# Re-banking the PSUM buffers of the last phase's expert pipeline, with matching PE waits and a tidy-up of the final load-and-add step

A Trainium2 kernel in raw Bass, reviewed for correctness before it was run.

## The reference

~~~python
import numpy as np
import jax
import jax.numpy as jnp
def _softmax(x, axis=-1):
    return jax.nn.softmax(x, axis=axis)
def _gelu(x):
    return jax.nn.gelu(x, approximate=True)
def _silu(x):
    return jax.nn.silu(x)
def _sigmoid(x):
    return jax.nn.sigmoid(x)
def _layernorm(x, axis=-1, eps=1e-05):
    m = jnp.mean(x, axis=axis, keepdims=True)
    v = jnp.var(x, axis=axis, keepdims=True)
    return (x - m) / jnp.sqrt(v + eps)
def _scatter_add(tgt, idx, src, axis=0):
    return tgt.at[idx].add(src)
def _segment_sum(src, seg, n):
    return jax.ops.segment_sum(src, seg, n)
kernel_name = 'mk_seq_preln_d2_jaxref_r4_c1d18b'
def setup_inputs(seed: int=0):
    np.random.seed(seed)
    _w = jnp.asarray
    def _L0_attn_setup():
        import jax, jax.numpy as jnp
        import numpy as np
        B, T, C, H = (2, 512, 256, 16)
        D = C // H
        def _alibi_slopes(n_heads):
            return 2.0 ** (-(8.0 / n_heads) * jnp.arange(1, n_heads + 1, dtype=jnp.float32))
        key = jax.random.key(seed)
        k1, k2, k3 = jax.random.split(key, 3)
        return {'x': jax.random.normal(k1, (B, T, C), dtype=jnp.float32), 'w_attn': jax.random.normal(k2, (C, 3 * C), dtype=jnp.float32) * 0.02, 'b_attn': jnp.zeros((3 * C,), dtype=jnp.float32), 'w_proj': jax.random.normal(k3, (C, C), dtype=jnp.float32) * 0.02, 'b_proj': jnp.zeros((C,), dtype=jnp.float32)}
    _L0_attn_in = _L0_attn_setup()
    def _L0_ffn_setup():
        import jax, jax.numpy as jnp
        import numpy as np
        B, S, D, H, E = (4, 512, 256, 16, 4)
        key = jax.random.key(seed)
        ks = jax.random.split(key, 8)
        w = lambda k, shape: jax.random.normal(k, shape, jnp.float32) * 0.02
        return {'x': jax.random.normal(ks[0], (B, S, D), jnp.float32), 'router_w': w(ks[1], (D, E)), 'router_b': jnp.zeros((E,), jnp.float32), 'wq': w(ks[2], (E, D, D)), 'bq': jnp.zeros((E, D), jnp.float32), 'wk': w(ks[3], (E, D, D)), 'bk': jnp.zeros((E, D), jnp.float32), 'wv': w(ks[4], (E, D, D)), 'bv': jnp.zeros((E, D), jnp.float32), 'wo': w(ks[5], (E, D, D)), 'bo': jnp.zeros((E, D), jnp.float32)}
    _L0_ffn_in = _L0_ffn_setup()
    def _L1_attn_setup():
        import jax, jax.numpy as jnp
        import numpy as np
        D_MODEL = 256
        N_HEADS = 16
        D_K = D_MODEL // N_HEADS
        THETA = 10000.0
        def _rope(x, pos):
            half = D_K // 2
            inv_freq = THETA ** (-jnp.arange(0, half, dtype=jnp.float32) * 2.0 / D_K)
            ang = pos[:, None].astype(jnp.float32) * inv_freq[None, :]
            cos, sin = (jnp.cos(ang), jnp.sin(ang))
            x1, x2 = (x[..., 0::2], x[..., 1::2])
            r1 = x1 * cos - x2 * sin
            r2 = x1 * sin + x2 * cos
            out = jnp.stack([r1, r2], axis=-1).reshape(x.shape)
            return out
        key = jax.random.key(seed)
        ks = jax.random.split(key, 5)
        b, s = (4, 512)
        sc = 1.0 / np.sqrt(D_MODEL)
        return {'x': jax.random.normal(ks[0], (b, s, D_MODEL), dtype=jnp.float32), 'Wq': jax.random.normal(ks[1], (D_MODEL, D_MODEL), dtype=jnp.float32) * sc, 'Wk': jax.random.normal(ks[2], (D_MODEL, D_MODEL), dtype=jnp.float32) * sc, 'Wv': jax.random.normal(ks[3], (D_MODEL, D_MODEL), dtype=jnp.float32) * sc, 'Wo': jax.random.normal(ks[4], (D_MODEL, D_MODEL), dtype=jnp.float32) * sc}
    _L1_attn_in = _L1_attn_setup()
    def _L1_ffn_setup():
        import jax, jax.numpy as jnp
        import numpy as np
        TOP_K = 8
        CAPACITY = 128
        def _silu(x):
            return x * jax.nn.sigmoid(x)
        key = jax.random.key(seed)
        ks = jax.random.split(key, 7)
        B, S, H, E, I, Is = (2, 256, 256, 64, 128, 512)
        s = 0.05
        return {'hidden_states': jax.random.normal(ks[0], (B, S, H), jnp.float32), 'gate_w': jax.random.normal(ks[1], (H, E), jnp.float32) * s, 'shared_gate_w': jax.random.normal(ks[2], (H, 1), jnp.float32) * s, 'shared_gate_up_w': jax.random.normal(ks[3], (H, 2 * Is), jnp.float32) * s, 'shared_down_w': jax.random.normal(ks[4], (Is, H), jnp.float32) * s, 'expert_gate_up_w': jax.random.normal(ks[5], (E, H, 2 * I), jnp.float32) * s, 'expert_down_w': jax.random.normal(ks[6], (E, I, H), jnp.float32) * s}
    _L1_ffn_in = _L1_ffn_setup()
    _d = {'L0_attn_x': _L0_attn_in['x'], 'L0_attn_w_attn': _L0_attn_in['w_attn'], 'L0_attn_b_attn': _L0_attn_in['b_attn'], 'L0_attn_w_proj': _L0_attn_in['w_proj'], 'L0_attn_b_proj': _L0_attn_in['b_proj'], 'L0_ffn_router_w': _L0_ffn_in['router_w'], 'L0_ffn_router_b': _L0_ffn_in['router_b'], 'L0_ffn_wq': _L0_ffn_in['wq'], 'L0_ffn_bq': _L0_ffn_in['bq'], 'L0_ffn_wk': _L0_ffn_in['wk'], 'L0_ffn_bk': _L0_ffn_in['bk'], 'L0_ffn_wv': _L0_ffn_in['wv'], 'L0_ffn_bv': _L0_ffn_in['bv'], 'L0_ffn_wo': _L0_ffn_in['wo'], 'L0_ffn_bo': _L0_ffn_in['bo'], 'L1_attn_Wq': _L1_attn_in['Wq'], 'L1_attn_Wk': _L1_attn_in['Wk'], 'L1_attn_Wv': _L1_attn_in['Wv'], 'L1_attn_Wo': _L1_attn_in['Wo'], 'L1_ffn_gate_w': _L1_ffn_in['gate_w'], 'L1_ffn_shared_gate_w': _L1_ffn_in['shared_gate_w'], 'L1_ffn_shared_gate_up_w': _L1_ffn_in['shared_gate_up_w'], 'L1_ffn_shared_down_w': _L1_ffn_in['shared_down_w'], 'L1_ffn_expert_gate_up_w': _L1_ffn_in['expert_gate_up_w'], 'L1_ffn_expert_down_w': _L1_ffn_in['expert_down_w']}
    _x0 = _d['L0_attn_x']
    _d['L0_attn_x'] = jax.random.normal(jax.random.fold_in(jax.random.key(seed), 1), (4, 1024, 256), dtype=_x0.dtype)
    del _x0
    return _d
def reference(L0_attn_x, L0_attn_w_attn, L0_attn_b_attn, L0_attn_w_proj, L0_attn_b_proj, L0_ffn_router_w, L0_ffn_router_b, L0_ffn_wq, L0_ffn_bq, L0_ffn_wk, L0_ffn_bk, L0_ffn_wv, L0_ffn_bv, L0_ffn_wo, L0_ffn_bo, L1_attn_Wq, L1_attn_Wk, L1_attn_Wv, L1_attn_Wo, L1_ffn_gate_w, L1_ffn_shared_gate_w, L1_ffn_shared_gate_up_w, L1_ffn_shared_down_w, L1_ffn_expert_gate_up_w, L1_ffn_expert_down_w):
    def _L0_attn_ref(x, w_attn, b_attn, w_proj, b_proj):
        import jax, jax.numpy as jnp
        import numpy as np
        B, T, C, H = (2, 512, 256, 16)
        D = C // H
        def _alibi_slopes(n_heads):
            return 2.0 ** (-(8.0 / n_heads) * jnp.arange(1, n_heads + 1, dtype=jnp.float32))
        b, t, c = x.shape
        qkv = (x @ w_attn + b_attn).reshape(b, t, 3, H, D).transpose(2, 0, 3, 1, 4)
        q, k, v = (qkv[0], qkv[1], qkv[2])
        scores = jnp.einsum('bhtd,bhsd->bhts', q, k) / jnp.sqrt(jnp.float32(D))
        slopes = _alibi_slopes(H)
        pos = jnp.arange(t, dtype=scores.dtype)
        scores = scores + slopes[None, :, None, None] * pos[None, None, None, :]
        causal = jnp.tril(jnp.ones((t, t), dtype=bool))
        scores = jnp.where(causal[None, None], scores, -jnp.inf)
        attn = jax.nn.softmax(scores, axis=-1)
        y = jnp.einsum('bhts,bhsd->bhtd', attn, v)
        y = y.transpose(0, 2, 1, 3).reshape(b, t, c)
        return y @ w_proj + b_proj
    def _L0_ffn_ref(x, router_w, router_b, wq, bq, wk, bk, wv, bv, wo, bo):
        import jax, jax.numpy as jnp
        import numpy as np
        B, S, D, H, E = (4, 512, 256, 16, 4)
        b, s, d = x.shape
        e_total = router_w.shape[-1]
        h = H
        hd = d // h
        sm_scale = 0.5
        logits = x @ router_w + router_b
        probs = jax.nn.softmax(logits, axis=-1)
        _, top2 = jax.lax.top_k(probs, 2)
        out = jnp.zeros_like(x)
        bidx = jnp.arange(b)[:, None]
        for e in range(e_total):
            member = (top2 == e).any(-1)
            w_tok = jnp.where(member, probs[..., e], 0.0)
            order = jnp.argsort((~member).astype(jnp.int32), axis=-1, stable=True)
            xg = jnp.take_along_axis(x, order[..., None], axis=1)
            validg = jnp.take_along_axis(member, order, axis=1)
            wg = jnp.take_along_axis(w_tok, order, axis=1)
            q = (xg @ wq[e] + bq[e]).reshape(b, s, h, hd)
            k = (xg @ wk[e] + bk[e]).reshape(b, s, h, hd)
            v = (xg @ wv[e] + bv[e]).reshape(b, s, h, hd)
            att = jnp.einsum('bqhd,bkhd->bhqk', q, k) * sm_scale
            att = jnp.where(validg[:, None, None, :], att, -1000000000.0)
            att = jax.nn.softmax(att, axis=-1)
            y = jnp.einsum('bhqk,bkhd->bqhd', att, v).reshape(b, s, d)
            y = y @ wo[e] + bo[e]
            out = out.at[bidx, order].add(wg[..., None] * y)
        return out
    def _L1_attn_ref(x, Wq, Wk, Wv, Wo):
        import jax, jax.numpy as jnp
        import numpy as np
        D_MODEL = 256
        N_HEADS = 16
        D_K = D_MODEL // N_HEADS
        THETA = 10000.0
        def _rope(x, pos):
            half = D_K // 2
            inv_freq = THETA ** (-jnp.arange(0, half, dtype=jnp.float32) * 2.0 / D_K)
            ang = pos[:, None].astype(jnp.float32) * inv_freq[None, :]
            cos, sin = (jnp.cos(ang), jnp.sin(ang))
            x1, x2 = (x[..., 0::2], x[..., 1::2])
            r1 = x1 * cos - x2 * sin
            r2 = x1 * sin + x2 * cos
            out = jnp.stack([r1, r2], axis=-1).reshape(x.shape)
            return out
        b, s, _ = x.shape
        pos = jnp.arange(s)
        def split_heads(t):
            return t.reshape(b, s, N_HEADS, D_K).transpose(0, 2, 1, 3).reshape(b * N_HEADS, s, D_K)
        q = split_heads(x @ Wq.T)
        k = split_heads(x @ Wk.T)
        v = split_heads(x @ Wv.T)
        q = _rope(q, pos)
        k = _rope(k, pos)
        score = jnp.einsum('bqd,bkd->bqk', q, k)
        causal = jnp.tril(jnp.ones((s, s), dtype=bool))
        score = jnp.where(causal[None], score, -jnp.inf)
        attn = jax.nn.softmax(score / jnp.sqrt(jnp.float32(D_K)), axis=-1)
        out = jnp.einsum('bqk,bkd->bqd', attn, v)
        out = out.reshape(b, N_HEADS, s, D_K).transpose(0, 2, 1, 3).reshape(b, s, D_MODEL)
        return out @ Wo.T
    def _L1_ffn_ref(hidden_states, gate_w, shared_gate_w, shared_gate_up_w, shared_down_w, expert_gate_up_w, expert_down_w):
        import jax, jax.numpy as jnp
        import numpy as np
        TOP_K = 8
        CAPACITY = 128
        def _silu(x):
            return x * jax.nn.sigmoid(x)
        B, S, H = hidden_states.shape
        x = hidden_states.reshape(-1, H)
        T = x.shape[0]
        E = gate_w.shape[1]
        Is = shared_gate_up_w.shape[1] // 2
        I = expert_gate_up_w.shape[2] // 2
        gu = x @ shared_gate_up_w
        shared = _silu(gu[:, :Is]) * gu[:, Is:] @ shared_down_w
        shared = shared * jax.nn.sigmoid(x @ shared_gate_w)
        logits = x @ gate_w
        probs = jax.nn.softmax(logits.astype(jnp.float32), axis=-1)
        w, idx = jax.lax.top_k(probs, TOP_K)
        w = (w / jnp.sum(w, axis=-1, keepdims=True)).astype(x.dtype)
        e_flat = idx.reshape(-1)
        w_flat = w.reshape(-1)
        A = e_flat.shape[0]
        tok = jnp.arange(A) // TOP_K
        onehot = jax.nn.one_hot(e_flat, E, dtype=jnp.int32)
        pos = jnp.take_along_axis(jnp.cumsum(onehot, axis=0) - 1, e_flat[:, None], axis=1)[:, 0]
        slot = jnp.minimum(pos, CAPACITY)
        buf = jnp.zeros((E, CAPACITY + 1, H), x.dtype).at[e_flat, slot].set(x[tok])
        gu_e = jnp.einsum('ech,ehf->ecf', buf, expert_gate_up_w)
        act = _silu(gu_e[..., :I]) * gu_e[..., I:]
        out_e = jnp.einsum('eci,eih->ech', act, expert_down_w)
        y = out_e[e_flat, slot] * w_flat[:, None]
        y = jnp.where((pos < CAPACITY)[:, None], y, jnp.zeros_like(y))
        y = y.reshape(T, TOP_K, H).sum(axis=1)
        return (y + shared).reshape(B, S, H)
    x = L0_attn_x
    x = x + _L0_attn_ref(_layernorm(x, axis=-1), L0_attn_w_attn, L0_attn_b_attn, L0_attn_w_proj, L0_attn_b_proj)
    x = x + _L0_ffn_ref(_layernorm(x, axis=-1), L0_ffn_router_w, L0_ffn_router_b, L0_ffn_wq, L0_ffn_bq, L0_ffn_wk, L0_ffn_bk, L0_ffn_wv, L0_ffn_bv, L0_ffn_wo, L0_ffn_bo)
    x = x + _L1_attn_ref(_layernorm(x, axis=-1), L1_attn_Wq, L1_attn_Wk, L1_attn_Wv, L1_attn_Wo)
    x = x + _L1_ffn_ref(_layernorm(x, axis=-1), L1_ffn_gate_w, L1_ffn_shared_gate_w, L1_ffn_shared_gate_up_w, L1_ffn_shared_down_w, L1_ffn_expert_gate_up_w, L1_ffn_expert_down_w)
    return x
_drawn_inputs = setup_inputs
def setup_inputs(seed=0):
    import zlib
    import numpy as np
    out = dict(_drawn_inputs(seed))
    spreads = {'L0_attn_b_attn': (0.0, 0.1),
     'L0_attn_b_proj': (0.0, 0.1),
     'L0_ffn_router_b': (0.0, 0.661),
     'L0_ffn_bq': (0.0, 0.8),
     'L0_ffn_bk': (0.0, 0.8),
     'L0_ffn_bv': (0.0, 0.444),
     'L0_ffn_bo': (0.0, 0.1)}
    factors = {'L0_ffn_wq': 8.0, 'L0_ffn_wk': 8.0, 'L0_ffn_wv': 6.811, 'L0_ffn_wo': 3.067}
    for name, (base, spread) in spreads.items():
        noise = np.random.default_rng([zlib.crc32(name.encode()), seed]).standard_normal(out[name].shape)
        drawn = base * np.exp(spread * noise) if base else spread * noise
        out[name] = jnp.asarray(drawn.astype(out[name].dtype))
    for name, factor in factors.items():
        out[name] = (out[name] * factor).astype(out[name].dtype)
    return out
~~~

## The kernel before

This version failed with a data race:

~~~text
PsumBankConflict: PSUM bank conflict (core 0): Activation READ(PSUM) and the earlier PE WRITE(PSUM) both use PSUM bank 4, partitions 0-31, and nothing orders them: the earlier instruction is PE instruction #15852 and engine Activation is only synchronized with PE instructions through #15842. Two engines may not access one 2048-byte PSUM bank within the same 32-partition quadrant at the same time, reads included and whether or not their bytes overlap (here partitions 0-127 on PE and 0-127 on Activation): the bank is one single-ported RAM per partition and the hardware does not arbitrate. On trn2 the NEFF runs to completion and NRT reports TRAINIUM_NC_ERROR_TYPE_PSUM_COLLISION (NRT_EXEC_COMPLETED_WITH_ERR, code 1004), a colliding read can return corrupted data and a colliding Activation or DVE write is mostly dropped; measured for every pairing of a PE write, an Activation read or write and a DVE read or write in one block, clean across quadrants and across banks. Order the two with a semaphore wait, or put them on different banks. (neuron-cc's scheduler fences such pairs, in a pass concourse does not run; Tile serializes the accesses to each PSUM bank.)
Prior Instruction I-18455 :  PE Matmult out=[dt.float32@PSUM_set+2432:[[4096, 128], [1, 128]]] in=[dt.float32@ident_set:[[128, 128], [1, 128]], dt.float32@P_set+448:[[6144, 128], [1, 128]]] start_tensor_calc=True stop_tensor_calc=True is_transpose=True tile_size=(128, 128) tile_position=(0, 0)  update:S[ex_turn]++1
[cut]
~~~

Parts that the change does not touch are left out, as marked.

~~~python
from contextlib import ExitStack
import numpy as np
import concourse.bass as bass
from concourse import mybir
ALU = mybir.AluOpType
ACT = mybir.ActivationFunctionType
AX = mybir.AxisListType
F32 = mybir.dt.float32
BF16 = mybir.dt.bfloat16
I32 = mybir.dt.int32
B, T, C, H, D = 4, 1024, 256, 16, 16
NT = T // 128
E0 = 4
UROWS = 1152
E1, I1, IS, CAP = 64, 128, 512, 128
NTOK = B * T
EPS = 1e-5
NEG = -1e30
NP = 12
NR0 = 44
NR1 = 49
ENGINE_SEMS = ["pe_a", "pe_s", "pe_v", "act_a", "act_p", "act_o", "act_x", "dve_a", "dve_x", "pool_x",
               "pool_r"]
DMA_SEMS = (["x_in", "res_in", "x1_out", "x2_out", "sc", "xw_out", "wt_out", "mask_in", "wo_in", "next_in",
             "yg_out", "gx0", "gx1", "setup", "xg_zero", "y_zero"]
            + [f"sp{w}{g}" for w in range(2) for g in range(4)] + [f"mrow{g}" for g in range(4)])
LAST_SEMS = ["sh_pe", "sh_act", "sh_dve", "ex_turn", "ex_xt", "ex_up", "ex_sig", "ex_mul", "ex_at", "ex_down",
             "ex_y", "list_in", "w_sh"] + [f"x3_in{b}" for b in range(B)] + [f"xn_in{b}" for b in range(B)] + [
             f"ew{i}" for i in range(5)] + [f"eg{i}" for i in range(6)] + ["add", "ye_in", "fin", "out_st"]
class Layer:
    def __init__(self, name, units, nt, causal, scale):
# ... lines 32 to 46 left out
PE_ACT = ("xt", "qp", "vp", "mt", "yt", "xu")
PE_DVE = ("s1", "nt", "op", "lg", "rm")
class Order:
# ... lines 50 to 58 left out
    def raises(self, kind, ix):
# ... lines 60 to 68 left out
        return {"s2": [("pe_s", 1), ("act_p", 1)], "pv": [("pe_v", 1)], "po": [("act_o", 1)],
# ... lines 70 to 75 left out
                "xw": [("xw_out", 16)], "wt": [("wt_out", 16)],
                "sp": [(f"sp{ix[1]}{2 * ix[2] + h}", 16) for h in range(2)] if kind == "sp" else None,
                "mr": [(f"mrow{ix[1]}", 16)] if kind == "mr" else None,
                "mk": [("mask_in", 64)], "wo": [("wo_in", 32)], "nx": [("next_in", 112)], "zx": [("xg_zero", 16)], "zy": [("y_zero", 16)], "yo": [("yg_out", 16)],
                }[kind]
    def add(self, *task):
        kind, ix = task[0], task[1:]
        self.tasks.append(task)
        for name, amount in self.raises(kind, ix):
            self.count[name] = self.count.get(name, 0) + amount
            self.value[name, task] = self.count[name]
        if kind in PE_ACT or kind in PE_DVE or kind == "qr":
            self.slot[task] = len(self.slots)
            self.slots.append(task)
# ... lines 90 to 94 left out
    def evacuated(self, task):
        u = self.slot[task]
        if u < 2:
            return None
        old = self.slots[u - 2]
        return ("act_a" if old[0] in PE_ACT else "dve_a",) + old
# ... lines 101 to 219 left out
def build(nc, d, out):
    ctx = ExitStack()
    with ctx:
        def sb(name, shape, dt=F32):
            return ctx.enter_context(nc.sbuf_tensor(name, shape, dt))
        def dram(name, shape, dt=F32):
            return nc.dram_tensor(name, shape, dt, kind="Internal").ap()
# ... lines 227 to 250 left out
        RTB = sb("RTB", [128, B, NT, 4])
# ... lines 252 to 258 left out
        M = sb("M", [128, 2, 2, NT, 4])
        RD = sb("RD", [128, 4, 4])
# ... lines 261 to 265 left out
        QK = sb("QK", [128, 2, 2, 4, T])
        VA = sb("VA", [128, 2, NT, H, 17])
        P = sb("P", [128, NP, 512])
        XF = sb("XF", [128, NT, C])
        XT = sb("XT", [128, 2, T])
        XR = sb("XR", [128, NT, C])
        NR = sb("NR", [128, NT, C])
        YT = sb("YT", [128, 2, T])
        QF = sb("QF", [128, 2, T])
        ON = sb("ON", [128, NT, C])
        OT = sb("OT", [128, 2, 512])
        W = sb("W", [128, 6, 2, C])
        COS = sb("COS", [128, T])
        SIN = sb("SIN", [128, T])
        ROWS = sb("ROWS", [128, T])
        GX = sb("GX", [128, 2, 2, C])
        RT = sb("RT", [128, 2, 512])
        MR, BV, BO = ROWS[0:4, :], ROWS[32:33, 0:C], ROWS[64:65, 0:C]
        PSUM = ctx.enter_context(nc.psum_tensor("PSUM", [128, 8, 512], F32))
        SLOT = [PSUM[:, 2 * i:2 * i + 2, :] for i in range(2)]
        SCORE = [PSUM[:, 4 + i, :] for i in range(3)]
        PO = PSUM[:, 7, :]
        S = {k: ctx.enter_context(nc.semaphore(k)) for k in ENGINE_SEMS + DMA_SEMS}
        L = {k: ctx.enter_context(nc.semaphore(k)) for k in LAST_SEMS}
        arrived, cleared, left, released = [ctx.enter_context(nc.semaphore(f"bar{i}")) for i in range(4)]
# ... lines 291 to 301 left out
        def attention_pe(e, O, ly):
# ... lines 303 to 306 left out
            for task in O.tasks:
# ... lines 308 to 336 left out
                elif kind == "vp":
# ... lines 338 to 340 left out
                    for x, t in enumerate(ly.tiles(c)):
                        if not l1:
                            e.matmul(f[:, 256 * x:256 * x + 256], ones[32:33, :], BV, start=True, stop=False)
                        for k in range(2):
                            mm = e.matmul(f[:, 256 * x:256 * x + 256], XT[:, k, 128 * t:128 * t + 128],
                                          W[:, 2, k, :], start=(k == 0 and l1), stop=(k == 1))
                    mm.then_inc(S["pe_a"], 1)
                elif kind == "s1":
# ... lines 349 to 355 left out
                    for x in range(2):
                        r = 64 * pr + 32 * x
                        mm = e.matmul(s[:, x, 0:k1 - k0], QK[r:r + 31, par, 0, g, 128 * qt:128 * qt + 128],
                                      QK[r:r + 31, par, 1, g, k0:k1], start=True, stop=not diag,
                                      skip_group_check=diag)
                    if diag:
                        for x in range(2):
                            mm = e.matmul(s[:, x, k1 - k0 - 128:k1 - k0], identb[:, :], maskA[:, :],
                                          start=False, stop=True, skip_group_check=True)
                    mm.then_inc(S["pe_a"], 1)
                elif kind == "mt":
# ... lines 367 to 371 left out
                    for t in range(ly.nt):
                        mm = e.matmul(flat(s)[0:4, 128 * t:128 * t + 128], M[:, g % 2, 0, t, :], ident[:, :],
                                      start=True, stop=True)
                    mm.then_inc(S["pe_a"], 1)
                elif kind == "s2":
# ... lines 377 to 384 left out
                    mm = e.matmul(o[:, 0:q1 - q0], QK[32 * j:32 * j + 32, par, 1, g, 128 * kt:128 * kt + 128],
                                  QK[32 * j:32 * j + 32, par, 0, g, q0:q1], start=True, stop=not diag,
                                  skip_group_check=diag)
                    if diag:
                        mm = e.matmul(o[:, 0:128], identb[:, :], maskB[:, :], start=False, stop=True,
                                      skip_group_check=True)
                    mm.then_inc(S["pe_s"], 1)
                elif kind == "pv":
# ... lines 393 to 404 left out
                    for j in range(4):
                        n = O.s2n["s2", i, g, qc, kt, j]
                        w.wait_ge("act_p", "s2", i, g, qc, kt, j)
                        mm = e.matmul(PO[32 * j:32 * j + 17, a:b], VA[:, par, kt, 4 * g + j, :],
                                      P[:, n % NP, 0:q1 - q0], start=(kt == 0), stop=(kt == kts[-1]),
                                      skip_group_check=True)
                    mm.then_inc(S["pe_v"], 1)
                elif kind == "nt":
# ... lines 413 to 426 left out
                elif kind == "op":
# ... lines 428 to 432 left out
                    for x, t in enumerate(ly.tiles(c)):
                        if not l1:
                            e.matmul(f[:, 256 * x:256 * x + 256], ones[64:65, :], BO, start=True, stop=False)
                        for k in range(2):
                            mm = e.matmul(f[:, 256 * x:256 * x + 256], YT[:, k, 128 * t:128 * t + 128],
# ... lines 438 to 455 left out
                elif kind == "rm" and l0:
                    w.wait_ge("dve_x", "rc", i, 11)
                    e.matmul(s[:, 0, 0:32], upper[:, :], sm[:, 7, :], start=True, stop=True)
                    e.matmul(s[:, 1, 0:32], ones[:, :], sm[:, 7, :], start=True, stop=True).then_inc(S["pe_a"], 1)
                elif kind == "rm":
                    w.wait_ge("dve_x", "rc", i, 25)
                    e.matmul(s[:, 0, :], upper[:, :], routed("mask"), start=True, stop=False)
                    e.matmul(s[:, 0, :], ones[:, :], routed("pre"), start=False, stop=True).then_inc(S["pe_a"], 1)
        def attention_act(e, O, ly):
            w = Waits(e, S, O)
            moe, l1 = ly.name == "moe", ly.name == "l1"
            n = ly.n
            for task in O.tasks:
# ... lines 469 to 472 left out
                if kind in ("xt", "yt", "xu"):
# ... lines 474 to 488 left out
                    e.activation(dst[:, :, 512 * c:512 * c + ly.wide(c)], s[:, :, 0:ly.wide(c)],
                                 ACT.Copy).then_inc(S["act_a"], 1)
                elif kind == "qp":
                    _, _, wi, g2 = task
# ... lines 493 to 501 left out
                elif kind == "vp":
# ... lines 503 to 506 left out
                    e.activation(VA[:, par, 4 * c:4 * c + m, :, 0:16],
                                 flat(s)[:, 0:256 * m].rearrange("p (t h d) -> p t h d", t=m, d=16),
                                 ACT.Copy).then_inc(S["act_a"], 1)
                elif kind == "mt":
                    g = task[2]
# ... lines 512 to 515 left out
                    w.wait_ge("pe_a", *task)
                    e.activation(MR[:, 0:n], flat(s)[0:4, 0:n], ACT.Copy).then_inc(S["act_a"], 1)
                elif kind == "s2":
                    _, _, g, qc, kt, j = task
# ... lines 520 to 526 left out
                elif kind == "po":
# ... lines 528 to 532 left out
                    w.wait_ge("pe_v", "pv", i, g, qc, ly.key_tiles(qc)[-1])
                    e.activation(OT[:, qc, 0:ly.wide(qc)], PO[:, 0:ly.wide(qc)], ACT.Copy).then_inc(S["act_o"], 1)
                elif kind == "rx":
                    w.wait_ge("dve_x", "rc", i, 17 if l1 else 12)
                    ex = routed("ex") if l1 else sm[:, 6, :]
                    e.activation(ex, ex, ACT.Exp).then_inc(S["act_x"], 1)
        def attention_dve(e, O, ly):
            w = Waits(e, S, O)
            l0, moe, l1 = ly.name == "l0", ly.name == "moe", ly.name == "l1"
            route = None
            for task in O.tasks:
                kind, i = task[0], task[1]
                if task in O.slot:
                    s = SLOT[O.slot[task] % 2]
                if kind == "s1":
# ... lines 548 to 554 left out
                    e.tensor_reduce(M[:, g % 2, c, qt, 2 * pr:2 * pr + 2], s[:, :, 0:k1 - k0], AX.X, ALU.max,
                                    negate=True).then_inc(S["dve_a"], 1)
                elif kind == "mc":
                    g = task[2]
# ... lines 559 to 648 left out
                elif kind in ("rs", "cr"):
                    x = 0 if kind == "rs" else 1
                    w.wait_ge("dve_x", "ba" if x == 0 else "ca", i)
                    e.tensor_scalar(rstd[:, x, :], mv[:, x, :, 1], EPS, None, ALU.add).then_inc(S["dve_x"], 1)
                elif kind == "lg" and l0:
                    w.wait_ge("dve_x", "rc", i - 1, NR0 - 1)
# ... lines 655 to 676 left out
        def route0(e, w, i):
            names = ["L", "t1", "oh1", "L2", "t2", "oh2", "ex", "mask", "pre", "pos", "tmp", "tot"]
            R = {nm: sm[:, k, :].rearrange("p (t e) -> p t e", e=E0) for k, nm in enumerate(names)}
            V = {nm: sm[:, 12 + k, 0:NT] for k, nm in enumerate(["m1", "x1", "m2", "x2", "s", "d1", "d2"])}
# ... lines 681 to 735 left out
            for k, oh, dd in ((0, "oh1", V["d1"]), (1, "oh2", V["d2"])):
# ... lines 737 to 740 left out
                w.wait_ge("dve_x", "rc", i, 32 + 4 * k)
                yield e.tensor_scalar(dd, dd, base[:, 0:1], None, ALU.add).then_inc(x, 1)
                w.wait_ge("dve_x", "rc", i, 33 + 4 * k)
                yield e.tensor_copy(RTB[:, i, :, :].bitcast(I32)[:, :, k], dd).then_inc(x, 1)
            yield e.tensor_scalar(base[:, :], base[:, :], float(E0 * UROWS), None, ALU.add).then_inc(x, 1)
            yield e.tensor_copy(nfl[0:1, E0 * i:E0 * i + E0], nf[0:1, :]).then_inc(x, 1)
            yield e.tensor_scalar(up, nf[0:1, :], 127.0, None, ALU.add).then_inc(x, 1)
            w.wait_ge("dve_x", "rc", i, 41)
            yield e.tensor_copy(smi[:, :], up).then_inc(x, 1)
            w.wait_ge("dve_x", "rc", i, 42)
            yield e.tensor_scalar(cnt[0:1, E0 * i:E0 * i + E0], smi[:, :], 7, None,
                                  ALU.logical_shift_right).then_inc(x, 1)
        def routed(name):
# ... lines 754 to 756 left out
        def route1(e, w, i):
            R = {nm: routed(nm).rearrange("p (t e) -> p t e", e=E1) for nm in ("L", "rep", "mask", "ex", "pre", "pos", "w")}
# ... lines 759 to 815 left out
            w.wait_ge("dve_x", "rc", i, 47)
            yield e.tensor_scalar(tokid[:, :], tokid[:, :], float(T), None, ALU.add).then_inc(x, 1)
        def attention_pool(e, O, ly):
            w = Waits(e, S, O)
            l1 = ly.name == "l1"
            for task in O.tasks:
# ... lines 822 to 843 left out
                elif kind == "gx":
# ... lines 845 to 849 left out
                    for k in range(2):
                        e.indirect_dma_start(
                            out=GX[:, t % 2, k, :], out_offset=None, in_=yg_d,
                            in_offset=bass.IndirectOffsetOnAxis(ap=RTB[:, i, :, :].bitcast(I32)[:, t, k:k + 1], axis=0)
                        ).then_inc(S[f"gx{t % 2}"], 16)
# ... lines 855 to 859 left out
                elif kind == "pl" and l1:
                    k = task[2]
                    w.wait_ge("dve_x", "rc", i, NR1 - 1)
                    e.indirect_dma_start(
                        out=list_d, out_offset=bass.IndirectOffsetOnAxis(ap=dlist[:, k:k + 1], axis=0),
                        in_=tlist[:, k // 8:k // 8 + 1], in_offset=None, bounds_check=E1 * CAP - 1,
                        oob_is_err=False).then_inc(S["sc"], 16)
                elif kind == "pl":
# ... lines 868 to 870 left out
                    e.indirect_dma_start(
                        out=xg_d, out_offset=bass.IndirectOffsetOnAxis(
                            ap=RTB[:, i, :, :].bitcast(I32)[:, k // 2, k % 2:k % 2 + 1], axis=0),
                        in_=NR[:, k // 2, :], in_offset=None, bounds_check=B * E0 * UROWS - 1,
                        oob_is_err=False).then_inc(S["sc"], 16)
        def attention_sp(e, O, ly, v):
# ... lines 877 to 957 left out
        def next_unit(e, v):
# ... lines 959 to 963 left out
            for k, nm in enumerate(("bq", "bk")):
                e.dma_start(bq[:, k, :], d["L0_ffn_" + nm][row(v["nex"]), :].rearrange("o (g p) -> p (o g)", p=128),
                            allow_slow_non_contiguous=True).then_inc(done, 16)
            e.dma_start(BV, d["L0_ffn_bv"][row(v["nex"]), :]).then_inc(done, 16)
        l0 = causal_order(Layer("l0", B, NT, True, 0.25))
        l1 = causal_order(Layer("l1", B, NT, True, 0.25))
        units = {nt: unit_order(Layer("moe", 1, nt, False, 0.5)) for nt in range(1, NT + 1)}
        def setup_sp(e):
# ... lines 972 to 983 left out
            for k in range(2):
                e.dma_start(bq[:, k, :], ba[256 * k:256 * k + 256].rearrange("(g p) -> p g", p=128),
                            allow_slow_non_contiguous=True).then_inc(S["setup"], 16)
            e.dma_start(W[:, 3, :, :], kn_weights(d["L0_attn_w_proj"])).then_inc(S["setup"], 16)
            e.dma_start(BV, ba[512:768].partition_broadcast(1)).then_inc(S["setup"], 16)
# ... lines 989 to 1031 left out
            e.wait_ge(S["setup"], 48)
            e.tensor_scalar(rows, iota, nfp[:, 0:1], NEG, ALU.is_ge, ALU.mult).then_inc(S["dve_x"], 1)
        def before_l1_sp(e):
            for k, nm in enumerate(("w1_q", "w1_k", "w1_v", "w1_o", "w1_qs", "w1_ks")):
                e.dma_start(W[:, k, :, :], kn_weights(d[nm])).then_inc(S["setup"], 16)
            e.dma_start(rw[:, :, :], kn_weights(d["L1_ffn_gate_w"])).then_inc(S["setup"], 16)
            e.dma_start(COS[:, :], d["c_cos"]).then_inc(S["setup"], 16)
            e.dma_start(SIN[:, :], d["c_sin"]).then_inc(S["setup"], 16)
            for par in range(2):
                e.dma_start(QK[1:128:32, par, 1, :, :], d["c_zero"]).then_inc(S["setup"], 16)
            e.wait_ge(S["setup"], 16 * 11)
        NW, NX = 5, 6
        big = QK[:, :, :, :, :].rearrange("p a w g n -> p (a w g n)")
        def piece(at, n):
            return big[:, at:at + n]
        SH = [piece(2048 * k, 2048).rearrange("p (t c) -> p t c", c=C) for k in range(B)]
        WGU = piece(8192, 2048).rearrange("p (k n) -> p k n", k=2)
        WSD = piece(10240, 1024).rearrange("p (k n) -> p k n", k=4)
        AT = [piece(11264 + 512 * m, 512) for m in range(4)]
        YE = [XF, XR, NR, ON]
        VF = VA[:, :, :, :, :].rearrange("p a t h d -> p (a t h d)")
        EW = [(VF[:, 768 * x:768 * x + 512].rearrange("p (k n) -> p k n", k=2), VF[:, 768 * x + 512:768 * x + 768])
              for x in range(NW)]
        PF = P[:, :, :].rearrange("p a n -> p (a n)")
        XE = [PF[:, 320 * x:320 * x + 320] for x in range(NX)]
        YO = [PF[:, 2048 + 256 * x:2304 + 256 * x] for x in range(3)]
        XTE = [PF[:, 3072 + 256 * x:3328 + 256 * x] for x in range(4)]
        ATE = [PF[:, 4096 + 128 * x:4224 + 128 * x] for x in range(4)]
        gate = rstd[:, 0, :]
        TURN = [PSUM[:, 4, 256 * x:256 * x + 256] for x in range(2)]
        UP = [PSUM[:, 5, 256 * x:256 * x + 256] for x in range(2)]
        DOWN = [PSUM[:, 6, 256 * x:256 * x + 256] for x in range(2)]
        class Last:
            def __init__(self):
                self.tasks = []
                self.value = {}
                self.count = {}
                self.slots = []
                self.slot = {}
                shared = []
                for b in range(B):
                    shared += [("tr", b, 0), ("tr", b, 1), ("gt", b)]
                    for c in range(2):
                        shared += [("gu", b, c, m) for m in range(4)] + [("dn", b, c)]
                ahead = len(shared) // 2
                for task in shared[:ahead]:
                    self.add(*task)
                rest = shared[ahead:]
                for x in range(E1 + 3):
                    if x < E1:
                        self.add("tu", x)
                    if 0 <= x - 1 < E1:
                        self.add("up", x - 1)
                    if 0 <= x - 2 < E1:
                        self.add("do", x - 2)
                    while rest and (ahead - len(rest)) < ahead * (x + 1) / E1:
                        self.add(*rest.pop(0))
            def add(self, *task):
                self.tasks.append(task)
                for name in {"tr": ("sh_pe", "sh_act"), "gt": ("sh_pe", "sh_act"), "gu": ("sh_pe", "ex_sig", "sh_dve"),
                             "dn": ("sh_pe", "sh_dve"), "tu": ("ex_turn", "ex_xt"),
                             "up": ("ex_up", "ex_sig", "ex_mul", "ex_at"), "do": ("ex_down", "ex_y")}[task[0]]:
                    self.count[name] = self.count.get(name, 0) + 1
                    self.value[name, task] = self.count[name]
# ... lines 1096 to 1100 left out
            def evacuated(self, task):
                u = self.slot[task]
                if u < 2:
                    return None
                old = self.slots[u - 2]
                return ("sh_act" if old[0] in ("tr", "gt") else "sh_dve",) + old
        last = Last()
        def last_pe(e):
            w = Waits(e, L, last)
            e.wait_ge(L["w_sh"], 48)
            for task in last.tasks:
# ... lines 1112 to 1123 left out
                    mm.then_inc(L["sh_pe"], 1)
                elif kind == "gt":
                    b = task[1]
                    w.wait_ge("sh_act", "tr", b, 1)
                    for t in range(NT):
                        for k in range(2):
                            mm = e.matmul(s[:, 0, t:t + 1], XT[:, k, 128 * t:128 * t + 128], rw[:, k, 0:1],
                                          start=(k == 0), stop=(k == 1))
                    mm.then_inc(L["sh_pe"], 1)
                elif kind == "gu":
                    _, b, c, m = task
                    w.wait_ge("sh_act", "tr", b, c)
                    for x in range(2):
                        for k in range(2):
                            mm = e.matmul(s[:, x, :], WGU[:, k, IS * x + 128 * m:IS * x + 128 * m + 128],
                                          XT[:, k, 512 * c:512 * c + 512], start=(k == 0), stop=(k == 1))
                    mm.then_inc(L["sh_pe"], 1)
                elif kind == "dn":
                    _, b, c = task
                    w.wait_ge("sh_dve", "gu", b, c, 3)
                    f = flat(s)
                    for t in range(4):
                        for k in range(4):
                            mm = e.matmul(f[:, 256 * t:256 * t + 256], AT[k][:, 128 * t:128 * t + 128], WSD[:, k, :],
                                          start=(k == 0), stop=(k == 3))
                    mm.then_inc(L["sh_pe"], 1)
                elif kind == "tu":
                    x = task[1]
                    e.wait_ge(L[f"eg{x % NX}"], 16 * (x // NX + 1))
                    w.wait_ge("ex_xt", "tu", x - 2)
                    for k in range(2):
                        mm = e.transpose(TURN[x % 2][:, 128 * k:128 * k + 128], XE[x % NX][:, 128 * k:128 * k + 128],
                                         ident[:, :])
                    mm.then_inc(L["ex_turn"], 1)
                elif kind == "up":
                    x = task[1]
                    e.wait_ge(L[f"ew{x % NW}"], 32 * (x // NW + 1))
                    w.wait_ge("ex_xt", "tu", x)
                    w.wait_ge("ex_at", "up", x - 2)
                    for m in range(2):
                        for k in range(2):
                            mm = e.matmul(UP[x % 2][:, 128 * m:128 * m + 128], EW[x % NW][0][:, k, 128 * m:128 * m + 128],
                                          XTE[x % 4][:, 128 * k:128 * k + 128], start=(k == 0), stop=(k == 1))
                    mm.then_inc(L["ex_up"], 1)
                elif kind == "do":
                    x = task[1]
                    w.wait_ge("ex_at", "up", x)
                    w.wait_ge("ex_y", "do", x - 2)
                    e.matmul(DOWN[x % 2], ATE[x % 4], EW[x % NW][1], start=True, stop=True).then_inc(L["ex_down"], 1)
        def last_act(e):
            w = Waits(e, L, last)
            for task in last.tasks:
                kind = task[0]
                if task in last.slot:
                    s = SLOT[last.slot[task] % 2]
                if kind == "tr":
                    _, b, c = task
                    w.wait_ge("sh_pe", "gu", b - 1, c, 3)
                    w.wait_ge("sh_pe", *task)
                    e.activation(XT[:, :, 512 * c:512 * c + 512], s, ACT.Copy).then_inc(L["sh_act"], 1)
                elif kind == "gt":
                    b = task[1]
                    w.wait_ge("sh_dve", "dn", b - 1, 1)
                    w.wait_ge("sh_pe", *task)
                    e.activation(gate, s[:, 0, 0:NT], ACT.Sigmoid).then_inc(L["sh_act"], 1)
                elif kind == "gu":
                    _, b, c, m = task
                    if c > 0:
                        w.wait_ge("sh_pe", "dn", b, 0)
                    else:
                        w.wait_ge("sh_pe", "dn", b - 1, 1)
                    w.wait_ge("sh_pe", *task)
                    e.activation(AT[m], s[:, 0, :], ACT.Sigmoid).then_inc(L["ex_sig"], 1)
                elif kind == "tu":
                    x = task[1]
                    w.wait_ge("ex_up", "up", x - 4)
                    w.wait_ge("ex_turn", *task)
                    e.activation(XTE[x % 4], TURN[x % 2], ACT.Copy).then_inc(L["ex_xt"], 1)
                elif kind == "up":
                    x = task[1]
                    w.wait_ge("ex_down", "do", x - 4)
                    w.wait_ge("ex_up", *task)
                    e.activation(ATE[x % 4], UP[x % 2][:, 0:128], ACT.Sigmoid).then_inc(L["ex_sig"], 1)
        def last_dve(e):
            w = Waits(e, L, last)
            for task in last.tasks:
                kind = task[0]
                if task in last.slot:
                    s = SLOT[last.slot[task] % 2]
                if kind == "gu":
                    _, b, c, m = task
                    w.wait_ge("ex_sig", *task)
                    e.tensor_tensor(AT[m], AT[m], s[:, 0, :], ALU.mult).then_inc(L["fin"], 1)
                    e.wait_ge(L["fin"], 8 * b + 4 * c + m + 1)
                    e.tensor_tensor(AT[m], AT[m], s[:, 1, :], ALU.mult).then_inc(L["sh_dve"], 1)
                elif kind == "dn":
                    _, b, c = task
                    e.wait_ge(L[f"x3_in{b}"], 16)
                    w.wait_ge("sh_act", "gt", b)
                    w.wait_ge("sh_pe", *task)
                    f = flat(s)
                    for t in range(4):
                        mm = e.scalar_tensor_tensor(SH[b][:, 4 * c + t, :], f[:, 256 * t:256 * t + 256],
                                                    gate[:, 4 * c + t:4 * c + t + 1], SH[b][:, 4 * c + t, :],
                                                    ALU.mult, ALU.add)
                    mm.then_inc(L["sh_dve"], 1)
                elif kind == "up":
                    x = task[1]
                    w.wait_ge("ex_sig", *task)
                    e.tensor_tensor(ATE[x % 4], ATE[x % 4], UP[x % 2][:, 0:128], ALU.mult).then_inc(L["ex_mul"], 1)
                    w.wait_ge("ex_mul", *task)
                    e.tensor_tensor(ATE[x % 4], ATE[x % 4], UP[x % 2][:, 128:256], ALU.mult).then_inc(L["ex_at"], 1)
                elif kind == "do":
                    x = task[1]
                    if x >= 3:
                        e.wait_ge(L["add"], 16 * (x - 2))
                    w.wait_ge("ex_down", *task)
                    e.tensor_scalar(YO[x % 3], DOWN[x % 2], XE[x % NX][:, C + x:C + x + 1], None,
                                    ALU.mult).then_inc(L["ex_y"], 1)
            for b in range(B):
                w.wait_ge("sh_dve", "dn", b, 1)
                for h in range(2):
                    if b > 0 or h > 0:
                        e.wait_ge(L["ye_in"], 16 * (2 * b + h + 1))
                    else:
                        e.wait_ge(L["ye_in"], 16)
                    x = SH[b][:, 4 * h:4 * h + 4, :]
                    e.tensor_tensor(x, x, YE[b][:, 4 * h:4 * h + 4, :], ALU.add).then_inc(L["fin"], 1)
        def last_pool(e):
            w = Waits(e, L, last)
            def gather(x):
                if x >= NX:
                    w.wait_ge("ex_y", "do", x - NX)
                e.indirect_dma_start(out=XE[x % NX], out_offset=None, in_=xw_d,
                                     in_offset=bass.IndirectOffsetOnAxis(ap=lists[:, x:x + 1], axis=0)).then_inc(
                    L[f"eg{x % NX}"], 16)
            e.wait_ge(L["list_in"], 16)
            for x in range(3):
                gather(x)
            for x in range(E1):
                if x + 3 < E1:
                    gather(x + 3)
                w.wait_ge("ex_y", "do", x)
                if x > 0:
                    e.wait_ge(L["add"], 16 * x)
                e.indirect_dma_start(out=ye_d, out_offset=bass.IndirectOffsetOnAxis(ap=lists[:, x:x + 1], axis=0),
                                     in_=YO[x % 3], in_offset=None, compute_op=ALU.add).then_inc(L["add"], 16)
        def last_sp(e):
            w = Waits(e, L, last)
            e.dma_start(lists[:, :], list_d.rearrange("(s e) o -> s (e o)", e=E1)).then_inc(L["list_in"], 16)
            e.dma_start(NR[:, :, :], tokens(xw_d[0:NTOK, 0:C], 0)).then_inc(L["xn_in0"], 16)
            e.dma_start(WGU, kn_weights(d["L1_ffn_shared_gate_up_w"])).then_inc(L["w_sh"], 16)
            e.dma_start(WSD, kn_weights(d["L1_ffn_shared_down_w"])).then_inc(L["w_sh"], 16)
            e.dma_start(rw[:, :, 0:1], kn_weights(d["L1_ffn_shared_gate_w"]),
                        allow_slow_non_contiguous=True).then_inc(L["w_sh"], 16)
            def weights(x):
                if x >= NW:
                    w.wait_ge("ex_down", "do", x - NW)
                e.dma_start(EW[x % NW][0], kn_weights(d["L1_ffn_expert_gate_up_w"][x])).then_inc(L[f"ew{x % NW}"], 16)
                e.dma_start(EW[x % NW][1], d["L1_ffn_expert_down_w"][x]).then_inc(L[f"ew{x % NW}"], 16)
            for x in range(NW):
                weights(x)
            for b in range(B):
                e.dma_start(SH[b], tokens(x3_d, b)).then_inc(L[f"x3_in{b}"], 16)
            for task in last.tasks:
                if task[0] == "tr" and task[2] == 1 and task[1] + 1 < B:
                    w.wait_ge("sh_pe", *task)
                    e.dma_start(NR[:, :, :], tokens(xw_d[0:NTOK, 0:C], task[1] + 1)).then_inc(
                        L[f"xn_in{task[1] + 1}"], 16)
                elif task[0] == "do" and task[1] + NW < E1:
                    weights(task[1] + NW)
            e.wait_ge(L["add"], 16 * E1)
            w.wait_ge("sh_pe", "tr", B - 1, 1)
            for b in range(B):
                for h in range(2):
                    e.dma_start(YE[b][:, 4 * h:4 * h + 4, :], tokens(ye_d[0:NTOK, :], b)[:, 4 * h:4 * h + 4, :]).then_inc(
                        L["ye_in"], 16)
                    if b > 0 or h > 0:
                        pass
            o = out.rearrange("b (t p) c -> b p t c", p=128)
            for b in range(B):
                for h in range(2):
                    e.wait_ge(L["fin"], 32 + 2 * b + h + 1)
                    e.dma_start(o[b, :, 4 * h:4 * h + 4, :], SH[b][:, 4 * h:4 * h + 4, :]).then_inc(L["out_st"], 16)
            e.wait_ge(L["out_st"], 16 * 2 * B)
        first, final = S[ENGINE_SEMS[0]].num, S[DMA_SEMS[-1]].num
        def barrier(e, key):
            if key == "sp":
                e.wait_ge(arrived, 4)
                e.sem_clear(range(first, final + 1))
                e.sem_clear(arrived)
                e.sem_clear(released)
                e.sem_inc(cleared, 1)
                e.wait_ge(left, 4)
                e.sem_clear(cleared)
                e.sem_clear(left)
                e.sem_inc(released, 1)
            else:
                if key == "pool":
                    e.dma_reset()
                e.drain().then_inc(arrived, 1)
                e.wait_ge(cleared, 1)
                e.drain().then_inc(left, 1)
                e.wait_ge(released, 1)
        def unit_loop(e, key, unit):
            with e.Fori(0, B) as b:
                with e.Fori(0, E0) as ex:
                    u = b * E0 + ex
# ... lines 1332 to 1343 left out
        def _(e):
            setup_sp(e)
            barrier(e, "sp")
            attention_sp(e, l0, l0.layer, None)
            barrier(e, "sp")
            before_units_sp(e)
# ... lines 1350 to 1352 left out
            barrier(e, "sp")
            attention_sp(e, l1, l1.layer, None)
            barrier(e, "sp")
            last_sp(e)
# ... lines 1357 to 1392 left out
        def _(e):
# ... lines 1394 to 1397 left out
            barrier(e, "pool")
            unit_loop(e, "pool", lambda nt, v: None)
            barrier(e, "pool")
            attention_pool(e, l1, l1.layer)
            barrier(e, "pool")
            last_pool(e)
def shape_constants():
# ... lines 1405 to 1410 left out
    k["c_upper"] = np.triu(np.ones((128, 128), f), 1)
    k["c_iota"] = np.arange(T, dtype=f)[None, :]
    mask = np.where(np.triu(np.ones((128, 128)), 1) > 0, f(NEG), f(0)).astype(f)
    k["c_maskA"] = mask.astype(bf)
    k["c_maskB"] = np.ascontiguousarray(mask.T).astype(bf)
    k["c_e4"] = np.tile(np.arange(E0, 0, -1, dtype=f), (128, NT))
    k["c_eoff"] = np.tile(np.arange(E0, dtype=f) * UROWS, (128, NT))
    k["c_eoff1"] = np.tile(f(16384) - np.arange(E1, dtype=f), (128, NT))
    k["c_tokid"] = (np.arange(NT)[None, :] * 128 + np.arange(128)[:, None]).astype(f)
    k["c_list"] = (NTOK + np.arange(E1 * CAP) // E1).astype(np.int32)[:, None]
    slopes = (f(2.0) ** (f(-0.5) * np.arange(1, H + 1, dtype=f))).astype(f)
    al = (slopes[:, None] * np.arange(T, dtype=f)[None, :]).astype(f) * f(4.0)
    k["c_alibi"] = np.ascontiguousarray(al.reshape(4, 4, T).transpose(1, 0, 2))
    k["c_rows"] = np.ones((4, 4, T), f)
    k["c_zero"] = np.zeros((4, 4, T), f)
    half = D // 2
    inv = (f(10000.0) ** (-np.arange(0, half, dtype=f) * f(2.0) / f(D))).astype(f)
    ang = np.arange(T, dtype=f)[:, None] * inv[None, :]
    cos, sin = np.cos(ang).astype(f), np.sin(ang).astype(f)
    ct = np.repeat(cos.T, 2, axis=0)
    sn = np.repeat(sin.T, 2, axis=0)
    sn[0::2] *= f(-1)
    k["c_cos"] = np.ascontiguousarray(np.tile(ct, (8, 1)))
    k["c_sin"] = np.ascontiguousarray(np.tile(sn, (8, 1)))
    return k
def kernel(**inputs):
# ... lines 1437 to 1448 left out
    for n, x in a.items():
        arrays["in_" + n] = x
        d[n] = nc.dram_tensor("in_" + n, x.shape, mybir.dt.from_np(x.dtype), kind="ExternalInput").ap()
    out = nc.dram_tensor("out_0", (B, T, C), F32, kind="ExternalOutput").ap()
# ... lines 1453 to 1456 left out
~~~

## The change

The last phase runs the 64 routed experts, interleaved with the shared expert, as a pipeline of transpose, up-projection and down-projection. The change stops two engines from meeting in one PSUM bank. The transposed input and the down output become single buffers in banks 4 and 6, and the up output alternates between banks 5 and 7. PE therefore waits for the previous expert's evacuation rather than the one before it. Two branches without effect around the final reads of `ye_d` are removed.

~~~diff
--- before.py
+++ after.py
@@ -1057,11 +1057,11 @@
         YO = [PF[:, 2048 + 256 * x:2304 + 256 * x] for x in range(3)]
         XTE = [PF[:, 3072 + 256 * x:3328 + 256 * x] for x in range(4)]
         ATE = [PF[:, 4096 + 128 * x:4224 + 128 * x] for x in range(4)]
         gate = rstd[:, 0, :]
-        TURN = [PSUM[:, 4, 256 * x:256 * x + 256] for x in range(2)]
-        UP = [PSUM[:, 5, 256 * x:256 * x + 256] for x in range(2)]
-        DOWN = [PSUM[:, 6, 256 * x:256 * x + 256] for x in range(2)]
+        TURN = PSUM[:, 4, 0:256]
+        UP = [PSUM[:, 5 + 2 * x, 0:256] for x in range(2)]
+        DOWN = PSUM[:, 6, 0:256]
         class Last:
             def __init__(self):
                 self.tasks = []
                 self.value = {}
@@ -1149,11 +1149,11 @@
                     mm.then_inc(L["sh_pe"], 1)
                 elif kind == "tu":
                     x = task[1]
                     e.wait_ge(L[f"eg{x % NX}"], 16 * (x // NX + 1))
-                    w.wait_ge("ex_xt", "tu", x - 2)
+                    w.wait_ge("ex_xt", "tu", x - 1)
                     for k in range(2):
-                        mm = e.transpose(TURN[x % 2][:, 128 * k:128 * k + 128], XE[x % NX][:, 128 * k:128 * k + 128],
+                        mm = e.transpose(TURN[:, 128 * k:128 * k + 128], XE[x % NX][:, 128 * k:128 * k + 128],
                                          ident[:, :])
                     mm.then_inc(L["ex_turn"], 1)
                 elif kind == "up":
                     x = task[1]
@@ -1167,10 +1167,10 @@
                     mm.then_inc(L["ex_up"], 1)
                 elif kind == "do":
                     x = task[1]
                     w.wait_ge("ex_at", "up", x)
-                    w.wait_ge("ex_y", "do", x - 2)
-                    e.matmul(DOWN[x % 2], ATE[x % 4], EW[x % NW][1], start=True, stop=True).then_inc(L["ex_down"], 1)
+                    w.wait_ge("ex_y", "do", x - 1)
+                    e.matmul(DOWN, ATE[x % 4], EW[x % NW][1], start=True, stop=True).then_inc(L["ex_down"], 1)
         def last_act(e):
             w = Waits(e, L, last)
             for task in last.tasks:
                 kind = task[0]
@@ -1197,9 +1197,9 @@
                 elif kind == "tu":
                     x = task[1]
                     w.wait_ge("ex_up", "up", x - 4)
                     w.wait_ge("ex_turn", *task)
-                    e.activation(XTE[x % 4], TURN[x % 2], ACT.Copy).then_inc(L["ex_xt"], 1)
+                    e.activation(XTE[x % 4], TURN, ACT.Copy).then_inc(L["ex_xt"], 1)
                 elif kind == "up":
                     x = task[1]
                     w.wait_ge("ex_down", "do", x - 4)
                     w.wait_ge("ex_up", *task)
@@ -1237,17 +1237,14 @@
                     x = task[1]
                     if x >= 3:
                         e.wait_ge(L["add"], 16 * (x - 2))
                     w.wait_ge("ex_down", *task)
-                    e.tensor_scalar(YO[x % 3], DOWN[x % 2], XE[x % NX][:, C + x:C + x + 1], None,
+                    e.tensor_scalar(YO[x % 3], DOWN, XE[x % NX][:, C + x:C + x + 1], None,
                                     ALU.mult).then_inc(L["ex_y"], 1)
             for b in range(B):
                 w.wait_ge("sh_dve", "dn", b, 1)
                 for h in range(2):
-                    if b > 0 or h > 0:
-                        e.wait_ge(L["ye_in"], 16 * (2 * b + h + 1))
-                    else:
-                        e.wait_ge(L["ye_in"], 16)
+                    e.wait_ge(L["ye_in"], 16 * (2 * b + h + 1))
                     x = SH[b][:, 4 * h:4 * h + 4, :]
                     e.tensor_tensor(x, x, YE[b][:, 4 * h:4 * h + 4, :], ALU.add).then_inc(L["fin"], 1)
         def last_pool(e):
             w = Waits(e, L, last)
@@ -1297,10 +1294,8 @@
             for b in range(B):
                 for h in range(2):
                     e.dma_start(YE[b][:, 4 * h:4 * h + 4, :], tokens(ye_d[0:NTOK, :], b)[:, 4 * h:4 * h + 4, :]).then_inc(
                         L["ye_in"], 16)
-                    if b > 0 or h > 0:
-                        pass
             o = out.rearrange("b (t p) c -> b p t c", p=128)
             for b in range(B):
                 for h in range(2):
                     e.wait_ge(L["fin"], 32 + 2 * b + h + 1)
~~~

## The check

The check is the build for the chip, then a run in the instruction-level simulator with its race detector on. The run must end, and the outputs must be finite and agree with the reference within bounds. The ways it can end:

A. it passes
B. a data race: two accesses to the same memory (SBUF, PSUM or DRAM) that nothing orders, a PSUM bank conflict among them
C. a semaphore race: a wait that different increments can meet, or an increment or clear that is not ordered with a wait and can change what the wait sees
D. deadlock or hang: instructions wait on each other for ever, whether the build finds the cycle, the simulator stops, or the run times out
E. NaN or inf turns up in an output or on the way
F. wrong values: finite, but they differ from the reference by more than the check allows
G. a read of memory that was never written or still holds another tile's data, or an access out of bounds
H. the build refuses the kernel: no space, an operand or instruction that the hardware rules do not allow, or a check of the builder such as low-precision accumulation
I. the chip stops the program with an error

## The review, before the run

**TURN, bank 4.** PE writes it in `tu` x after `w.wait_ge("ex_xt", "tu", x - 1)`. ACT reads it after `ex_turn` of x and then raises `ex_xt`. Write and read alternate strictly, so the reported conflict (transpose of x=1 against the ACT copy of x=0) is closed. For x=0 the task `("tu", -1)` does not exist, as `-2` did not before.

**UP, banks 5 and 7.** PE `up` x waits `ex_at` of x-2. ACT reads columns 0:128 after `ex_up`. DVE reads after `ex_sig` and raises `ex_at` last. ACT on x and DVE on x-1 now sit in different banks, and the ACT read is ordered before the next PE write through DVE. Bank 7 was `PO` in attention. A barrier with drains separates the phases, and the last phase's `SLOT` buffers use only banks 0–3.

**DOWN, bank 6.** PE `do` x waits `ex_y` of x-1, and DVE reads after `ex_down`. This is safe. The second `start=True` in a bank clears bits only after the first group has finished.

**SLOT.** `gu` and `dn` are released by `sh_dve`, `tr` and `gt` by `sh_act`. The ACT read in `gu` precedes DVE through `ex_sig`. This is safe.

**Deadlock.** Every new wait names a task earlier in the common list, which PE, ACT and DVE walk in the same order. Gather x is issued after `do` x-4, which PE issues two steps before `tu` x. `do` x on DVE needs scatter x-3. No cycle exists.

**SBUF reuse.**
- `XE` (6 slots) is refilled after `ex_y` of x-6.
- `XTE` and `ATE` (4 slots) are rewritten after `ex_up` and `ex_down` of x-4.
- `YO` (3 slots) is rewritten after `add` reaches 16*(x-2).
- `EW` (5 slots) is refilled after `ex_down` of x-5.
- The `P` pieces end at 4608 of 6144, and the `VA` pieces fit.

**Semaphore counts.**
- `fin` gets 32 from `gu` and 8 from the final adds, all from DVE in order, so SP's `32 + 2 * b + h + 1` is sound.
- `add` has one scatter in flight at a time, because Pool waits `16 * x` first.
- `ew` collects two DMAs but is waited only at the full 32. `eg` has one DMA per slot. `x3_in{b}` and `xn_in{b}` have one semaphore per load. `w_sh` and `out_st` are waited only at totals.

**`ye_in`, the place that deserves the least trust.** After `add` reaches 1024, SP issues eight DMAs into `YE[b]` halves. Each ends `L["ye_in"], 16` and no wait stands between them. DVE then runs `e.wait_ge(L["ye_in"], 16 * (2 * b + h + 1))`, that is 16, 32, …, 128.

All eight transfers can be in flight together. The Trainium skill's DMA page says that a transfer's +16 is made of per-engine increments, that DMAs from one issuing engine do not complete in FIFO order, and that transfers in flight need a semaphore each.

The wait for 16 can therefore be met by, say, 9 increments of the first transfer and 7 of the second. DVE would then read `YE[0][:, 0:4, :]` before it has landed. Only the last wait, 128, is unambiguous.

The removed branch changed nothing: its `else` waited 16, the same value the formula gives for b=h=0. The removed `pass` on SP stood where a chaining wait could have been. The earlier run stopped at expert 1, so this tail was not reached. Elsewhere the author gives concurrent loads separate semaphores (`x3_in{b}`, `sp{w}{g}`, `mrow{g}`). A race detector should object to the wait itself, or failing that to the unordered read of `YE`.

**Values and shapes.** sigmoid(g)·g·u for both shared and routed experts, the gate product, the residual in `SH` and the routed sum from `ye_d` all match the reference. The padding entries of one expert's list are distinct rows, so the scatter-add has no duplicates there.

Chances: A 20%, B 9%, C 61%, D 2%, E 1%, F 4%, G 2%, H 1%, I 0%.

Forecast: C

## The result

The version failed with a semaphore race.

~~~text
SemaphoreRace: DVE (I-31434) waits for semaphore $172 ye_in >= 16, which can be met by SP (I-1497) (incremented it to 16) and also by SP (I-1504) (incremented it to 128): on hardware the wait may pass after either.
~~~

## The repair

A later version passed the same check. Against the failing version:

~~~diff
--- before.py
+++ after.py
@@ -20,19 +20,19 @@
 NR0 = 44
 NR1 = 49
 ENGINE_SEMS = ["pe_a", "pe_s", "pe_v", "act_a", "act_p", "act_o", "act_x", "dve_a", "dve_x", "pool_x",
                "pool_r"]
 DMA_SEMS = (["x_in", "res_in", "x1_out", "x2_out", "sc", "xw_out", "wt_out", "mask_in", "wo_in", "next_in",
              "yg_out", "gx0", "gx1", "setup", "xg_zero", "y_zero"]
             + [f"sp{w}{g}" for w in range(2) for g in range(4)] + [f"mrow{g}" for g in range(4)])
 LAST_SEMS = ["sh_pe", "sh_act", "sh_dve", "ex_turn", "ex_xt", "ex_up", "ex_sig", "ex_mul", "ex_at", "ex_down",
              "ex_y", "list_in", "w_sh"] + [f"x3_in{b}" for b in range(B)] + [f"xn_in{b}" for b in range(B)] + [
-             f"ew{i}" for i in range(5)] + [f"eg{i}" for i in range(6)] + ["add", "ye_in", "fin", "out_st"]
+             f"ew{i}" for i in range(5)] + [f"eg{i}" for i in range(6)] + ["add", "fin", "out_st"] + [f"ye_in{k}" for k in range(2 * B)]
 class Layer:
     def __init__(self, name, units, nt, causal, scale):
         self.name, self.units, self.nt, self.causal, self.scale = name, units, nt, causal, scale
         self.n = 128 * nt
         self.nch = (nt + 3) // 4
     def tiles(self, c):
         return range(4 * c, min(self.nt, 4 * c + 4))
     def wide(self, c):
         return min(self.n, 512 * c + 512) - 512 * c
@@ -1237,19 +1237,19 @@
                     x = task[1]
                     if x >= 3:
                         e.wait_ge(L["add"], 16 * (x - 2))
                     w.wait_ge("ex_down", *task)
                     e.tensor_scalar(YO[x % 3], DOWN, XE[x % NX][:, C + x:C + x + 1], None,
                                     ALU.mult).then_inc(L["ex_y"], 1)
             for b in range(B):
                 w.wait_ge("sh_dve", "dn", b, 1)
                 for h in range(2):
-                    e.wait_ge(L["ye_in"], 16 * (2 * b + h + 1))
+                    e.wait_ge(L[f"ye_in{2 * b + h}"], 16)
                     x = SH[b][:, 4 * h:4 * h + 4, :]
                     e.tensor_tensor(x, x, YE[b][:, 4 * h:4 * h + 4, :], ALU.add).then_inc(L["fin"], 1)
         def last_pool(e):
             w = Waits(e, L, last)
             def gather(x):
                 if x >= NX:
                     w.wait_ge("ex_y", "do", x - NX)
                 e.indirect_dma_start(out=XE[x % NX], out_offset=None, in_=xw_d,
                                      in_offset=bass.IndirectOffsetOnAxis(ap=lists[:, x:x + 1], axis=0)).then_inc(
@@ -1288,19 +1288,19 @@
                     e.dma_start(NR[:, :, :], tokens(xw_d[0:NTOK, 0:C], task[1] + 1)).then_inc(
                         L[f"xn_in{task[1] + 1}"], 16)
                 elif task[0] == "do" and task[1] + NW < E1:
                     weights(task[1] + NW)
             e.wait_ge(L["add"], 16 * E1)
             w.wait_ge("sh_pe", "tr", B - 1, 1)
             for b in range(B):
                 for h in range(2):
                     e.dma_start(YE[b][:, 4 * h:4 * h + 4, :], tokens(ye_d[0:NTOK, :], b)[:, 4 * h:4 * h + 4, :]).then_inc(
-                        L["ye_in"], 16)
+                        L[f"ye_in{2 * b + h}"], 16)
             o = out.rearrange("b (t p) c -> b p t c", p=128)
             for b in range(B):
                 for h in range(2):
                     e.wait_ge(L["fin"], 32 + 2 * b + h + 1)
                     e.dma_start(o[b, :, 4 * h:4 * h + 4, :], SH[b][:, 4 * h:4 * h + 4, :]).then_inc(L["out_st"], 16)
             e.wait_ge(L["out_st"], 16 * 2 * B)
         first, final = S[ENGINE_SEMS[0]].num, S[DMA_SEMS[-1]].num
         def barrier(e, key):
             if key == "sp":
~~~

## Why

**The fault.** After the expert loop, SP loads eight halves of the routed sum in a row:

`e.dma_start(YE[b][:, 4 * h:4 * h + 4, :], tokens(ye_d[0:NTOK, :], b)[:, 4 * h:4 * h + 4, :]).then_inc(` … `L["ye_in"], 16)`

The two waits before that loop, `e.wait_ge(L["add"], 16 * E1)` and `w.wait_ge("sh_pe", "tr", B - 1, 1)`, are passed once. Nothing inside the loop makes SP wait, so all eight transfers can be in flight together on one semaphore.

DVE consumes the halves one at a time behind `e.wait_ge(L["ye_in"], 16 * (2 * b + h + 1))`. The thresholds are 16, 32, …, 128. Each is meant to say that one particular half has landed, but below 128 it says only that this many increments have arrived, from any of the eight.

**The message.** The wait `ye_in >= 16` belongs to b = 0, h = 0, the only trip whose formula gives 16. The tool names the SP instruction that took the semaphore to 16 and the one that took it to 128. Since 8 × 16 = 128, the second is the last of the eight increments. I-1497 and I-1504 span eight consecutive numbers, which fits the eight starts. An increment from another half can release the wait, so passing it does not identify the half in `YE[0][:, 0:4, :]`.

**Where it came from.** The change did not introduce this. In the earlier version the `else` branch waited for 16, which the formula also gives at b = h = 0, and SP's `if` held only `pass`. That run stopped earlier, at the bank 4 conflict. With the banks rearranged, the run reported this semaphore race instead.

**The repair.** All three hunks belong to the cure.
- `LAST_SEMS` drops `"ye_in"` and adds `[f"ye_in{k}" for k in range(2 * B)]`, which is eight semaphores.
- SP raises `L[f"ye_in{2 * b + h}"], 16`.
- DVE waits `e.wait_ge(L[f"ye_in{2 * b + h}"], 16)`.

Each semaphore now has one DMA and one threshold equal to that DMA's full increment. The only way to satisfy the wait is for that half to have landed. This orders the data and does not merely quiet the checker. The eight loads also stay concurrent. No line of the repair is unrelated, and `fin` and `out_st` keep their uses unchanged.

**What the runs settle.** The later version passed with the new bank layout printed in the change. That supports both the PSUM fix and the rest of the phase.

**What they do not settle.** The failing run does not show whether the unordered read of `YE` would also have been reported, or whether its output would have differed. A wait on SP before each next load, so that only one transfer is in flight, should also remove the ambiguity at the cost of overlap (not run).

## On a chip

It can do harm on a chip: DVE may add whatever `YE[b]` held before, giving wrong output. This rests on the Trainium skill's page "DMA: Bandwidth & Descriptors", which says that increments of a later transfer in flight can fill a shared count before the earlier one has landed, and reports stale partitions seen on trn2. No run of this kernel on a chip is shown.

## The review in hindsight

The review forecast C and named the semaphore, the wait and the cause. The deciding step was to list the thresholds, "16, 32, …, 128", beside "no wait stands between them", and to conclude that "Only the last wait, 128, is unambiguous." It also saw that removing the two branches changed no behaviour, so the tidy-up could not have fixed anything.

Sorting the other shared semaphores by whether they are waited only at totals (`w_sh`, `out_st`, and `ew` at the full count of each pair of loads), come from one in-order engine (`fin`), or have one DMA at a time (`add`) left `ye_in` as the exception. The passing run agrees with that sorting.

One statement was given without its working: "The earlier run stopped at expert 1". The tool's operand offset 448 = 320 + 128 fits it: this is slot 1 of `XE`, which serves experts 1, 7, 13 and so on, though the offset alone does not single out expert 1. The stop lay before the tail in any case, so the forecast did not depend on it.

## What to carry to other kernels

When several DMAs in flight raise one semaphore, an intermediate threshold does not identify which transfer landed; the full total shows that all of them have. For each wait on a DMA semaphore, count the transfers raising it that can be outstanding when it is evaluated. If there is more than one and the threshold is below the count that all of them together reach, give each transfer its own semaphore. When a change lets a run get past an earlier failure, check the code that the earlier run never reached as if it were new.
